# A change to a kernel

A Trainium2 kernel in raw Bass. Each change is traced through the code before it is run; then its result is given, and at the end why.

## The inputs

From the reference program:

~~~python
kernel_name = 'mk_xattn_ffn_d4_seqx_r8_967e8f'
~~~

The reference program's inputs, by name, type and shape:

~~~text
x: float32 [4, 256, 256]
ctx_2048: float32 [4, 512, 256]
itok_BxS_0_1023: int32 [4, 256]
L0_ffn_gate_w: float32 [256, 768]
L0_ffn_up_w: float32 [256, 768]
L0_ffn_down_w: float32 [768, 256]
L0_ffn_gate_scale: float32 [768]
L0_ffn_up_scale: float32 [768]
L0_ffn_down_scale: float32 [256]
L1_xattn_W_kvc: float32 [256, 64]
L1_xattn_W_dq: float32 [256, 96]
L1_xattn_W_uq: float32 [96, 2048]
L1_xattn_W_qr: float32 [96, 1024]
L1_xattn_W_uk: float32 [64, 2048]
L1_xattn_W_kr: float32 [64, 64]
L1_xattn_W_uv: float32 [64, 2048]
L1_xattn_W_o: float32 [2048, 256]
L1_ffn_router_w: float32 [256, 8]
L1_ffn_w_gate: float32 [8, 256, 128]
L1_ffn_w_up: float32 [8, 256, 128]
L1_ffn_w_down: float32 [8, 128, 256]
L1_ffn_sw_gate: float32 [256, 256]
L1_ffn_sw_up: float32 [256, 256]
L1_ffn_sw_down: float32 [256, 256]
L2_xattn_ln_w: float32 [256]
L2_xattn_ln_b: float32 [256]
L2_xattn_wq: float32 [2048, 256]
L2_xattn_wq_scale: float32 []
L2_xattn_q_in_scale: float32 [256]
L2_xattn_wqx: float32 [2048, 256]
L2_xattn_wqx_scale: float32 []
L2_xattn_qx_in_scale: float32 [256]
L2_xattn_wk: float32 [1024, 256]
L2_xattn_wk_scale: float32 []
L2_xattn_k_in_scale: float32 [256]
L2_xattn_wv: float32 [1024, 256]
L2_xattn_wv_scale: float32 []
L2_xattn_v_in_scale: float32 [256]
L2_xattn_w_kv_x: float32 [2048, 256]
L2_xattn_qln_w: float32 [128]
L2_xattn_qln_b: float32 [128]
L2_xattn_kln_w: float32 [128]
L2_xattn_kln_b: float32 [128]
L2_xattn_qxln_w: float32 [128]
L2_xattn_qxln_b: float32 [128]
L2_xattn_kxln_w: float32 [128]
L2_xattn_kxln_b: float32 [128]
L2_xattn_wproj: float32 [256, 4096]
L2_xattn_proj_w_scale: float32 []
L2_xattn_proj_in_scale: float32 []
L2_xattn_proj_smooth: float32 [4096]
L2_ffn_gate_w: float32 [256, 8]
L2_ffn_w1: float32 [8, 256, 1024]
L2_ffn_b1: float32 [8, 1024]
L2_ffn_w2: float32 [8, 1024, 256]
L2_ffn_b2: float32 [8, 256]
L2_ffn_wd: float32 [8, 256, 32]
L2_ffn_wu: float32 [8, 32, 256]
L2_ffn_sw1: float32 [256, 1024]
L2_ffn_sb1: float32 [1024]
L2_ffn_sw2: float32 [1024, 256]
L2_ffn_sb2: float32 [256]
L2_ffn_swd: float32 [256, 32]
L2_ffn_swu: float32 [32, 256]
L3_xattn_wq: float32 [256, 256]
L3_xattn_bq: float32 [256]
L3_xattn_wkv: float32 [512, 256]
L3_xattn_bkv: float32 [512]
L3_xattn_wp: float32 [256, 256]
L3_xattn_bp: float32 [256]
L3_ffn_gate_w: float32 [1024, 256]
L3_ffn_gate_b: float32 [1024]
L3_ffn_val_w: float32 [1024, 256]
L3_ffn_val_b: float32 [1024]
L3_ffn_out_w: float32 [256, 1024]
L3_ffn_out_b: float32 [256]
~~~

## The kernel

This version passes the check below. Parts that the changes do not touch are left out, as marked.

~~~python
import struct
from contextlib import ExitStack
import concourse.bass as bass
from concourse import mybir
P = 128
B, S, D = 4, 256, 256
SK = 512
T = B * S
DC = D // P
HALF = 512
NH = T // HALF
QT = S // P
# ... lines 13 to 18 left out
U32 = mybir.dt.uint32
# ... lines 20 to 29 left out
    def sbuf(self, name, shape, dtype=F32):
        return self.stack.enter_context(self.nc.sbuf_tensor(name, shape, dtype))
    def sem(self, name):
        self.semaphores.append(self.nc.alloc_semaphore(name))
        return self.semaphores[-1]
# ... lines 35 to 38 left out
class Steps:
    def __init__(self, engine, semaphore):
        self.engine, self.semaphore, self.count = engine, semaphore, 0
    def do(self, instruction):
        self.mark(instruction)
        self.engine.wait_ge(self.semaphore, self.count)
    def mark(self, instruction):
        instruction.then_inc(self.semaphore, 1)
        self.count += 1
        return self.count
# ... lines 49 to 51 left out
def load_rows(g, sp):
    sp.dma_start(g.xn[:].rearrange("p c t -> p (c t)"), g.dram["x_rows"]).then_inc(g.rows_in, 16)
    keys = g.ctx[:].rearrange("p c t -> p (c t)")
    for b in range(B):
        sp.dma_start(keys[:, b * 2 * SK:(b + 1) * 2 * SK], g.dram["ctx_rows"][b]).then_inc(g.keys_in[b], 16)
# ... lines 57 to 77 left out
def layer_norm(nc, g, name, src, dst, weight=None, bias=None, loads=(), scratch=None,
               before=None, between=None, beside=None, more=None, twice=False, early=None):
    with ExitStack() as stack:
        mem = Memory(nc, stack)
# ... lines 82 to 169 left out
GROUP = 4
GROUPS = B * H // GROUP
EIGHT = H // 2
# ... lines 173 to 179 left out
class Heads:
# ... lines 181 to 195 left out
        for part, slots in Q_SLOTS:
# ... lines 197 to 214 left out
    def load_rows(self, sp, half, tile, scratch):
        b, first = half // 2, half % 2 * EIGHT
        src = scratch[b].rearrange("r (c h s) -> (r c) h s", c=HR, h=H)[:, first:first + EIGHT, :]
        sp.dma_start(tile[0:ROWS6, b % 2, first:first + EIGHT, :], src).then_inc(self.half_in[half], 16)
def turned_attention(nc, g, mem, name, heads, values, finish, added=None, first=None, loads_after=None):
    RING = 2 * GROUP
# ... lines 221 to 240 left out
    with nc.Block() as block:
# ... lines 242 to 364 left out
        def _(pool):
# ... lines 366 to 371 left out
            for n in range(STEPS):
                if n < GROUPS:
                    part = lambda r: max_parts[:, n % 2, r * 2 * GROUP:(r + 1) * 2 * GROUP]
# ... lines 375 to 380 left out
                    nc.gpsimd.tensor_tensor(part(2), max_rest[:], part(1), ALU.subtract).then_inc(parted, 1)
# ... lines 382 to 386 left out
class Splitter:
    def __init__(self, nc, mem, name, jobs, rest, slots, stores=()):
        self.nc, self.jobs, self.rest, self.slots, self.stores = nc, jobs, rest, slots, stores
        self.first, self.second, self.rest_done, self.third, self.stored = (
            mem.sem(name + s) for s in ("_first", "_second", "_rest", "_third", "_stored"))
    def scalar_step(self, act, i):
        if i < len(self.jobs):
# ... lines 394 to 396 left out
            self.nc.scalar.copy(parts[0], src).then_inc(self.first, 1)
# ... lines 398 to 400 left out
    def subtract_step(self, engine, issue, i):
        if i < len(self.jobs):
            src, parts, _ = self.jobs[i]
            engine.wait_ge(self.first, i + 1)
# ... lines 405 to 418 left out
        for done, dst, src in self.stores:
# ... lines 420 to 423 left out
class ChannelRows:
# ... lines 425 to 447 left out
    def jobs(self, b):
        def job(src, parts, a, ready):
            return src[:, a:a + HALF], [parts[:, r, a:a + HALF] for r in range(3)], ready
        keys = lambda act: act.wait_ge(self.g.keys_in[b], 16)
# ... lines 452 to 454 left out
    def send_k(self, sp, half):
        b, h, rows = half // 2, half % 2 * EIGHT, slice(half % 2 * P // 2, (half % 2 + 1) * P // 2)
        for slot, (_, part) in enumerate(PARTS):
            sp.dma_start(self.heads.k[slot * HR:(slot + 1) * HR, b % 2, h:h + EIGHT, :],
                         self.k_parts[rows, part, 2 * b * HALF:(2 * b + 2) * HALF]).then_inc(self.heads.half_in[half], 16)
    def send_q(self, sp, half):
        b, h, rows = half // 2, half % 2 * EIGHT, slice(half % 2 * P // 2, (half % 2 + 1) * P // 2)
        for slot, (part, _) in enumerate(PARTS):
            sp.dma_start(self.heads.q[slot * HR:(slot + 1) * HR, b % 2, h:h + EIGHT, :],
                         self.q_parts[rows, part, b * HALF:(b + 1) * HALF]).then_inc(self.heads.half_in[half], 16)
# ... lines 465 to 496 left out
        nc, steps = self.nc, Steps(dve, self.prep)
# ... lines 498 to 533 left out
        nc, steps = self.nc, self.late_steps
# ... lines 535 to 549 left out
        mem = Memory(nc, stack)
# ... lines 551 to 584 left out
def fp8_ffn(nc, g, latent):
    F = 768
    FC = F // P
    RESTS = 2
    with ExitStack() as stack:
        mem = Memory(nc, stack)
# ... lines 591 to 605 left out
        h_first, h_second, h_rest, h_third = (mem.sem("f0_h" + s) for s in ("first", "second", "rest", "third"))
# ... lines 607 to 610 left out
        gate, up, down = view(0, DC), view(1, DC), view(2, FC)
# ... lines 612 to 742 left out
def stream(nc, mem, name, count, multiply, evacuate, banks, act_share=2, beside=None, stores_of=(), gathers=None):
# ... lines 744 to 750 left out
    with nc.Block() as block:
# ... lines 752 to 779 left out
        def _(dve):
            steps = Steps(dve, steps_sem)
# ... lines 782 to 787 left out
def copy_out(nc, act, dst, src, scale=None):
    if act:
        return nc.scalar.copy(dst, src) if scale is None else nc.scalar.mul(dst, src, scale)
    return nc.vector.tensor_copy(dst, src) if scale is None else nc.vector.tensor_scalar(dst, src, scale, None, ALU.mult)
# ... lines 792 to 794 left out
EDGE = WINDOW - 1
ENTRIES = SK + 2 * EDGE - 2
NEG = -1.0e30
class LatentPrep:
    HP, QC, KVC, R = H // 2, 96, 64, 64
    NT, NG = T // P, T // 8
# ... lines 801 to 803 left out
    def __init__(self, nc, g, stack):
        QC, KVC, R, NT, NG = self.QC, self.KVC, self.R, self.NT, self.NG
        self.nc, self.g = nc, g
        mem = Memory(nc, stack)
        self.mem = mem
# ... lines 809 to 811 left out
        self.index = mem.sbuf("la_index", [P, NT, TRIPLE], U32)
# ... lines 813 to 815 left out
        flat = self.heads_t[:].rearrange("p h t -> p (h t)")
        def part(first, rows, *shape):
# ... lines 818 to 830 left out
        self.rot, self.zeros = part(7 * T, P, 2, KC, R), part(7 * T + 512, EDGE, TRIPLE * P)
# ... lines 832 to 846 left out
        for to, source in ((self.wkv_t, "la_kvc_t"), (self.wkr, "la_kr"), (self.wkv[:, :, 0:self.KVC], "la_kvc")):
            sp.dma_start(to, dram[source]).then_inc(self.w_in, 16)
    def load(self, sp):
        dram = self.g.dram
        for to, source in ((self.uq, "la_uq"), (self.uk, "la_uk"), (self.uv, "la_uv"), (self.wo, "la_wo")):
            sp.dma_start(to, dram[source]).then_inc(self.folds_in, 16)
        for to, source in ((self.rot, "la_key_rot"), (self.seg_f.bitcast(I32), "la_seg"), (self.offsets, "la_offsets")):
            sp.dma_start(to, dram[source]).then_inc(self.tables_in, 16)
        for to, source in ((self.wq[:, :, self.KVC:], "la_qr"), (self.wdq, "la_dq"), (self.others[:], "la_others"),
                           (self.query_rot[:], "la_query_rot")):
# ... lines 857 to 859 left out
        for r in (0, ENTRIES - EDGE):
            sp.dma_start(edge(r), self.zeros.unsqueeze(1).to_broadcast([EDGE, B, TRIPLE * P])).then_inc(self.pads_in, 16)
    def store_rows(self, sp):
        sp.wait_ge(self.pads_in, 32)
        sp.wait_ge(self.roped, 4)
        for b in range(B):
            for i in range(TRIPLE):
                first = EDGE - i
# ... lines 868 to 871 left out
    def clear(self, pool):
        self.nc.gpsimd.memset(self.zeros, 0.0).then_inc(self.cleared, 1)
# ... lines 874 to 939 left out
    def rotate_rows(self, dve):
        v, rows, tmp, KVC, HR2, R = self.nc.vector, self.rows, self.tmp, self.KVC, self.HR2, self.R
# ... lines 942 to 945 left out
        part = lambda tile, a, w: tile[:, :, a:a + w].rearrange("p (b k) d -> p b k d", b=B)
# ... lines 947 to 951 left out
    def find_windows(self, dve, half):
        v, NT, NG, invalid, seg_f = self.nc.vector, self.NT, self.NG, self.invalid, self.seg_f
        of_group = seg_f[:, NT:]
        keys = invalid[:, :, 1:]
# ... lines 956 to 965 left out
        steps = self.steps
# ... lines 967 to 972 left out
def latent_attention(nc, g, latent):
    QC, KVC, R, HD = 96, 64, 64, 128
    SCALE = float((HD + R) ** -0.5)
    HP = H // 2
    NT = T // P
    QG = 8
    W = SLOTS_LA * QG
# ... lines 980 to 982 left out
    RING = 4
    HR2 = R // 2
    with ExitStack() as stack:
        mem = Memory(nc, stack)
        w_out, heads_t, mean, index, invalid = latent.w_out, latent.heads_t, latent.mean, latent.index, latent.invalid
        others, query_rot, wq, wdq = latent.others, latent.query_rot, latent.wq, latent.wdq
        with ExitStack() as inner:
# ... lines 990 to 993 left out
            def gather(pool, t):
                for i in range(TRIPLE):
                    nc.gpsimd.indirect_dma_start(
                        out=gathered[:, t % RING, i * TRIPLE:(i + 1) * TRIPLE, :].rearrange("p k d -> p (k d)"), out_offset=None,
                        in_=g.key_windows.rearrange("b r i d -> (b r) (i d)"),
                        in_offset=bass.IndirectOffsetOnAxis(ap=index[:, t, i:i + 1], axis=0)).then_inc(gathered_in[t % RING], 16)
# ... lines 1000 to 1007 left out
            with ExitStack() as prep:
# ... lines 1009 to 1022 left out
                def evacuate(steps, i, bank, act):
                    h, n = divmod(i, NH)
                    first, place = n * HALF // QG, h % 2 * HP + h // 2
# ... lines 1026 to 1054 left out
            with nc.Block() as block:
# ... lines 1056 to 1189 left out
                def _(pool):
                    p = nc.gpsimd
                    steps = Steps(pool, pool_steps)
                    for t in range(NT):
                        rope = gathered[:, t % RING, :, KVC:]
                        rot = lambda part, a, w: query_rot[:, part, t % QT, a:a + w].unsqueeze(1).to_broadcast([P, WINDOW, w])
# ... lines 1196 to 1225 left out
def add_to_x(nc, g, mem, name, multiply, column=None):
    def evacuate(steps, i, bank, act):
        c, n = divmod(i, NH)
        dst = g.x[:, c, n * HALF:(n + 1) * HALF]
# ... lines 1230 to 1233 left out
E_N = 8
def gate(nc, g, mem, name, router, extra, capacity=None, beside=None, results=None):
    NT = T // P
# ... lines 1237 to 1239 left out
    else:
        comb_t, index, token_weight, indexed = results
    with ExitStack() as stack:
# ... lines 1243 to 1255 left out
        before = lmem.sbuf(name + "_gbefore", [P, P], BF16)
# ... lines 1257 to 1268 left out
        with nc.Block() as block:
            @block.gpsimd
            def _(pool):
                steps = Steps(pool, made)
                steps.do(nc.gpsimd.iota(place[:], pattern=[[1, E_N]], base=-E_N, channel_multiplier=0,
                                        allow_small_or_imprecise_dtypes=True))
                steps.do(nc.gpsimd.memset(before[:], 1.0))
                steps.do(nc.gpsimd.affine_select(out=before[:], in_=before[:], compare_op=ALU.is_gt, fill=0.0,
                                                 base=0, pattern=[[1, P]], channel_multiplier=-1))
                steps.do(nc.gpsimd.memset(comb[:], extra))
                steps.do(nc.gpsimd.memset(ones16[:], 1.0))
                if capacity is not None:
                    steps.do(nc.gpsimd.iota(row_of[:], pattern=[[capacity, 2], [2 * capacity, E_N]], base=-2 * capacity * E_N,
                                            channel_multiplier=0, allow_small_or_imprecise_dtypes=True))
# ... lines 1283 to 1291 left out
            def _(pe):
                for t in range(NT):
                    for c in range(DC):
                        last = nc.tensor.matmul(g.bank[0][:, t * E_N:(t + 1) * E_N], g.xn[:, c, t * P:(t + 1) * P],
# ... lines 1296 to 1328 left out
            def _(dve):
                steps = Steps(dve, steps_done)
# ... lines 1331 to 1364 left out
                else:
# ... lines 1366 to 1376 left out
                    v.tensor_copy(index[:], index_f[:]).then_inc(indexed, 1)
# ... lines 1378 to 1403 left out
        def evacuate(steps, i, bank, act):
            e, n = divmod(i, NH)
            return copy_out(nc, act, combined[:, e, n * HALF:(n + 1) * HALF], bank[:])
        stream(nc, mem, name + "_spread", E1 * NH, multiply, evacuate, g.bank)
    return combined
class QuantWeights:
# ... lines 1410 to 1412 left out
    def __init__(self, nc, g, stack):
        self.nc, self.g = nc, g
        mem = Memory(nc, stack)
# ... lines 1416 to 1445 left out
        jobs = [(self.flat(raw, q4, c), [parts[:, r, c, q4 * HALF:(q4 + 1) * HALF] for r in range(3)], None)
# ... lines 1447 to 1450 left out
    def flat(self, raw, q4, c):
# ... lines 1452 to 1462 left out
    def prepare(self, dve):
        v, g = self.nc.vector, self.g
        steps = Steps(dve, self.prepared)
# ... lines 1466 to 1486 left out
    def activate(self, act):
        for i, (raw, s, q4, c) in enumerate(self.blocks):
            act.wait_ge(self.turned, i + 1)
            self.nc.scalar.mul(self.flat(raw, q4, c), self.g.bank[4 + i % 4][:], self.w_col[:, s, c:c + 1]).then_inc(self.centred, 1)
# ... lines 1491 to 1497 left out
def swiglu_mixture(nc, g, quant):
    N = E_N + 2
    with ExitStack() as stack:
        mem = Memory(nc, stack)
# ... lines 1502 to 1508 left out
        layer_norm(nc, g, "ln_f1", g.x, g.xn, loads=[(router[:], g.dram["f1_router"])] + quant.small(), more=load_more)
# ... lines 1510 to 1514 left out
        with nc.Block() as block:
            @block.tensor
            def _(pe):
                def up(i):
# ... lines 1519 to 1521 left out
                    for j in range(2):
                        wt = w[:, e, j, :].rearrange("p (c h) -> p c h", c=DC)
                        for c in range(DC):
                            last = nc.tensor.matmul(g.bank[2 * (i % 2) + j][:], wt[:, c, :],
                                                    g.xn[:, c, n * HALF:(n + 1) * HALF], start=(c == 0), stop=(c == DC - 1))
                    last.then_inc(up_done, 1)
                def down(i):
# ... lines 1529 to 1535 left out
                for i in range(NH * N + 2):
                    if i < NH * N:
                        up(i)
                    if i >= 2:
                        down(i - 2)
# ... lines 1541 to 1571 left out
CAPACITY = int(T * 1.25 / E_N)
SLOTS = 2 * CAPACITY
EXPERT_ROWS = E_N * SLOTS
def gelu_mixture(nc, g, ternary, early):
    F = 1024
    FC = F // P
    R = 32
    N = E_N + 1
    NT = T // P
    SC = -(-SLOTS // P)
    FULL = SLOTS // P
    LAST = SLOTS - FULL * P
    assert SLOTS <= HALF and 0 < LAST < P
    J = FC + 1
    rows = lambda j: P if j < FC else R
    slot_rows = lambda c: P if c < FULL else LAST
    with ExitStack() as stack:
        mem = Memory(nc, stack)
        router = mem.sbuf("f2_router", [P, DC, E_N])
        b1 = mem.sbuf("f2_b1", [P, N, FC])
        b2 = mem.sbuf("f2_b2", [N, D])
        wd = mem.sbuf("f2_wd", [P, N, DC, R])
# ... lines 1594 to 1600 stand in the diff
        def blank_rows(sp):
            sp.wait_ge(zeroed, 1)
# ... lines 1603 to 1609 stand in the diff
            (w1[:, 0], g.dram["f2_w1"][E_N]), (w2[:, 0], g.dram["f2_w2"][E_N])])
        shared_hid = mem.sbuf("f2_shared_hid", [P, 4, HALF])
# ... lines 1612 to 1618 stand in the diff
        class Shared:
            items = [(j, n) for j in range(J) for n in range(NH)]
            def up(self, pe, i):
                j, n = self.items[i]
                if i >= 2:
                    pe.wait_ge(shared_gelu, i - 1)
                for c in range(DC):
                    wt = w1[:, 0, c, j * P:(j + 1) * P] if j < FC else wd[:, E_N, c, :]
                    last = nc.tensor.matmul(g.bank[2 + i % 2][0:rows(j), :], wt, g.xn[:, c, n * HALF:(n + 1) * HALF],
                                            start=(c == 0), stop=(c == DC - 1))
                last.then_inc(shared_made, 1)
            def down(self, pe, i):
# ... lines 1631 to 1639 left out
            def multiply(self, pe, half):
                n = len(self.items)
                for i in range(n // 2) if half == 0 else range(n // 2, n + 2):
                    if i < n:
                        self.up(pe, i)
                    if i >= 2:
                        self.down(pe, i - 2)
# ... lines 1647 to 1652 left out
                    nc.scalar.activation(shared_hid[0:rows(j), i % 4, :], g.bank[2 + i % 2][0:rows(j), :], ACT.Gelu,
                                         bias=bias).then_inc(shared_gelu, 1)
            def prepare(self, dve):
                pass
# ... lines 1657 to 1663 stand in the diff
                        nc.gpsimd.indirect_dma_start(
# ... lines 1665 to 1681 stand in the diff
        returned = [mem.sem(f"f2_returned{t}") for t in range(NT)]
        made, act_read, dve_read, weighed, summed, x_done = (
            mem.sem("f2_" + s) for s in ("made", "act_read", "dve_read", "weighed", "summed", "xadd"))
        TOTAL_AT = 3
# ... lines 1686 to 1688 left out
        for e in range(E_N):
            plan += [("up", e, j) for j in range(J)]
            plan += [("total", e, 0)] if e == TOTAL_AT else []
            plan += front(e + 1) if e + 1 < E_N else []
            plan += [("down", e, c) for c in range(SC)]
# ... lines 1694 to 1696 left out
        bank = lambda item: g.bank[place[item] % 4]
        def on_act(item):
            kind, _, k = item
            return kind in ("up", "weight", "key") or kind == "turn" and k % 2 == 1
        def is_read(item):
            before = plan[:place[item] + 1]
# ... lines 1703 to 1720 stand in the diff
                    sp.dma_start(arrived[0:LAST, e % 2, FULL, :],
                                 g.sent[first + FULL * P:first + SLOTS]).then_inc(rows_in[e % 2], 16)
                sp.wait_ge(sent, 16 * 2 * NT)
                fetch(0)
                fetch(1)
                for e in range(E_N):
                    if e >= 2:
# ... lines 1728 to 1733 stand in the diff
                        sp.wait_ge(ternary.bias_steps, ternary.BIAS_STEPS)
# ... lines 1735 to 1743 stand in the diff
                def bank_free(item):
                    if place[item] >= 4:
                        pe.wait_ge(*is_read(plan[place[item] - 4]))
                def up_weight(e, j, c):
                    return w1[:, weights(e), c, j * P:(j + 1) * P] if j < FC else wd[:, e, c, :]
                def turn(e):
                    pe.wait_ge(rows_in[e % 2], 32 * (e // 2 + 1))
                    for c in range(DC):
                        item = ("turn", e, c)
                        bank_free(item)
                        for k in range(SC):
                            r = slot_rows(k)
                            last = nc.tensor.transpose(bank(item)[:, k * P:k * P + r], arrived[0:r, e % 2, k, c * P:(c + 1) * P],
                                                       g.ident[0:r, 0:r])
                        last.then_inc(made, 1)
                def up(e):
                    pe.wait_ge(w_in[weights(e)], 32 * (e // 2 + 1))
                    for c in range(DC):
                        pe.wait_ge(*is_read(("turn", e, c)))
                    for j in range(J):
                        item = ("up", e, j)
                        bank_free(item)
                        for c in range(DC):
                            last = nc.tensor.matmul(bank(item)[0:rows(j), 0:SLOTS], up_weight(e, j, c), gathered[:, c, :],
                                                    start=(c == 0), stop=(c == DC - 1))
                        last.then_inc(made, 1)
                def down(e):
                    pe.wait_ge(*is_read(("up", e, J - 1)))
                    for c in range(SC):
                        item = ("down", e, c)
                        bank_free(item)
                        for j in range(J):
                            wt = w2[:, weights(e), j, :] if j < FC else wu[:, e, :]
                            last = nc.tensor.matmul(bank(item)[0:slot_rows(c), 0:D],
                                                    hid[0:rows(j), j, c * P:c * P + slot_rows(c)], wt,
# ... lines 1779 to 1785 left out
                for e in range(E_N):
                    up(e)
                    if e == TOTAL_AT:
                        item = ("total", e, 0)
                        bank_free(item)
                        ternary.total(pe, bank(item)).then_inc(made, 1)
                    if e + 1 < E_N:
                        turn(e + 1)
                    down(e)
                def key(i):
                    item = ("key", E_N, i)
                    bank_free(item)
                    early.make_key(pe, i, bank(item)).then_inc(made, 1)
                for j in range(2):
                    item = ("weight", E_N, j)
                    bank_free(item)
                    early.turn_weight(pe, j, bank(item)).then_inc(made, 1)
                for i in range(KEYS_FIRST):
                    key(i)
                for t in range(NT):
                    n, at = divmod(t * P, HALF)
                    pe.wait_ge(weighed, 2 * t + 2)
                    for c in range(DC):
                        last = nc.tensor.matmul(g.bank[4 + 2 * n + c][:, at:at + P], of_token[:, t, 0, c * P:(c + 1) * P],
# ... lines 1810 to 1814 left out
            def _(act):
                for item in plan:
# ... lines 1817 to 1820 left out
                    if kind == "turn":
                        nc.scalar.copy(gathered[:, k, :], bank(item)[:, 0:SLOTS]).then_inc(act_read, 1)
                    elif kind == "weight":
                        early.copy_weight(k, bank(item)).then_inc(act_read, 1)
                    elif kind == "key":
                        early.add_bias(k, bank(item)).then_inc(act_read, 1)
                        act.wait_ge(*is_read(item))
                        if k == 0:
                            act.wait_ge(ternary.steps_done, ternary.STEPS_OF_SUM + ternary.PIECES * ternary.PASSES)
                        early.splitter.scalar_step(act, k)
                    else:
                        bias = b1[:, e, k:k + 1] if k < FC else 0.0
                        nc.scalar.activation(hid[0:rows(k), k, :], bank(item)[0:rows(k), 0:SLOTS], ACT.Gelu,
                                             bias=bias).then_inc(act_read, 1)
                early.splitter.scalar_step(act, DC * B)
            @block.vector
            def _(dve):
                summed_pieces = rounded_passes = 0
                for item in plan:
# ... lines 1840 to 1843 left out
                    if kind == "total":
                        ternary.take_total(dve, bank(item)).then_inc(dve_read, 1)
                        dve.wait_ge(*is_read(item))
                        ternary.invert_gamma(dve)
# ... lines 1848 to 1856 stand in the diff
                        ternary.sum_step(dve, summed_pieces)
                        summed_pieces += 1
                    if e > TOTAL_AT or e == TOTAL_AT and kind == "down":
                        if rounded_passes < ternary.PIECES * ternary.PASSES:
                            ternary.round_step(dve, rounded_passes)
                            rounded_passes += 1
                    if item == ("down", E_N - 2, SC - 1):
                        early.round_weights(dve)
                split = lambda i: early.splitter.subtract_step(dve, nc.vector, i)
                split(0)
                split(1)
# ... lines 1868 to 1874 stand in the diff
                    nc.vector.scalar_tensor_tensor(out=of_token[:, t, 0, :], in0=of_token[:, t, 0, :],
                                                   scalar=token_weight[:, t, 0:1], in1=of_token[:, t, 1, :],
                                                   op0=ALU.mult, op1=ALU.add).then_inc(weighed, 1)
                dve.wait_ge(summed, NT)
                for n in range(NH):
                    for c in range(DC):
                        dst = g.x[:, c, n * HALF:(n + 1) * HALF]
                        nc.vector.tensor_tensor(dst, dst, g.bank[4 + 2 * n + c][:], ALU.add).then_inc(x_done, 1)
# ... lines 1883 to 1896 stand in the diff
    steps.do(v.tensor_scalar(grid.bitcast(U16), low.bitcast(U16), 0x7F80, None, ALU.bitwise_and))
    steps.do(v.tensor_scalar(grid, grid, 2.0 ** -6, 1.5 * 2.0 ** 20, ALU.max, ALU.mult))
class Grids:
# ... lines 1900 to 1905 left out
        self.low_made, self.steps, self.rounded = mem.sem("qa_low_made"), mem.sem("qa_grid_steps"), mem.sem("qa_rounded")
        self.stepped = 0
    def scale(self, act, j):
# ... lines 1909 to 1911 left out
        for c in range(DC):
            self.nc.scalar.mul(self.low[:, j % 2, c], self.g.xn[:, c, n * HALF:(n + 1) * HALF],
                               self.quant.in_recip[:, s, c:c + 1]).then_inc(self.low_made, 1)
    def round(self, dve, j, piece):
# ... lines 1916 to 1918 left out
        if piece == 0:
# ... lines 1920 to 1922 left out
            steps = Steps(dve, self.steps)
# ... lines 1924 to 1926 left out
        elif piece == 1:
# ... lines 1928 to 1931 left out
        else:
            dve.wait_ge(self.steps, self.stepped)
            dst = self.g.xn[:, :, half] if s == self.quant.QX else self.xq[:, s, :, half]
            v.tensor_tensor(dst, self.wide[:], grid, ALU.subtract).then_inc(self.rounded, 1)
    def wait(self, pe, s, n):
        pe.wait_ge(self.rounded, self.jobs.index((s, n)) + 1)
class Values:
    def __init__(self, count, multiply, dst):
        self.count, self.multiply, self.dst = count, multiply, dst
    def __call__(self, i, bank):
        return self.multiply(i, bank)
def head_rows(nc, g, mem, name, count, project, dst, column, values, beside=None, grids=None):
# ... lines 1944 to 2009 left out
def head_rows_by_four(nc, g, mem, name, count, project, dst, column, values, quant, act_copies=(), beside=None):
# ... lines 2011 to 2114 left out
def attention_rows(nc, g, mem, name, tiles, segments, score, product, evacuate, prepare, finish, tiles_per_out,
                   project_out, add_out, load_more=None):
    W = SK // segments
# ... lines 2118 to 2128 left out
    with nc.Block() as block:
# ... lines 2130 to 2159 left out
        def _(dve):
            for i in range(tiles + 5):
# ... lines 2162 to 2167 left out
                if 1 <= i <= tiles:
# ... lines 2169 to 2172 left out
                    for s in range(segments):
                        part = probs[:, t % 3, s * W:(s + 1) * W]
                        nc.vector.tensor_scalar(part, part, sums[:, t % 4, s:s + 1], None, ALU.mult).then_inc(divided, 1)
# ... lines 2176 to 2218 left out
def quantized_attention(nc, g, quant):
# ... lines 2220 to 2223 left out
    with ExitStack() as stack:
        mem = Memory(nc, stack)
# ... lines 2226 to 2230 left out
        with quant.self_part as first:
            fmem = Memory(nc, first)
# ... lines 2233 to 2238 left out
            layer_norm(nc, g, "ln_a2", g.x, g.xn, weight=ln[:, 0, :], bias=ln[:, 1, :], twice=True,
                       loads=[(wp, g.dram["qa_wproj"][:, 0:H])])
            def split_out_weights(mem, name, wp, parts, rest):
                flat = wp.rearrange("p h d -> p (h d)")
                return Splitter(nc, mem, name, [(flat[:, a:a + HALF], [parts[:, r, a:a + HALF] for r in range(3)], None)
# ... lines 2244 to 2349 left out
        with ExitStack() as second:
# ... lines 2351 to 2375 left out
            def evacuate(steps, i, bank, act):
                raw, dst, q4, c, scaled = centred[i]
                return copy_out(nc, act, dst[:, c, q4 * HALF:(q4 + 1) * HALF], bank[:],
                                w_col[:, QX, c:c + 1] if scaled else None)
            stream(nc, smem, "qa_cross_centred", len(centred), multiply, evacuate, g.bank)
            for n in range(NH):
                with ExitStack() as hs:
                    hmem = Memory(nc, hs)
                    def project_q(i, bank):
                        for c in range(DC):
                            last = nc.tensor.matmul(bank[:], wqx[:, c, i * HD:(i + 1) * HD], g.xn[:, c, n * HALF:(n + 1) * HALF],
# ... lines 2387 to 2434 left out
NT = T // P
def to_tokens(nc, g, mem, name, src, dst, chunks):
    def multiply(i, bank):
        for r in range(4):
            t, c = divmod(4 * i + r, chunks)
# ... lines 2440 to 2446 stand in the diff
        t4, c = divmod(i, chunks)
        for r in range(min(4, tiles)):
            last = nc.tensor.transpose(bank[:, r * P:(r + 1) * P], src[:, 4 * t4 + r, c * P:(c + 1) * P], g.ident[:])
        return last
    def evacuate(steps, i, bank, act):
        t4, c = divmod(i, chunks)
        w = min(4, tiles) * P
        return copy_out(nc, act, dst[:, c, t4 * HALF:t4 * HALF + w], bank[:, 0:w])
    stream(nc, mem, name, max(1, tiles // 4) * chunks, multiply, evacuate, g.bank)
# ... lines 2456 to 2465 left out
def int8_attention(nc, g, ternary, early):
    HD = 16
    V_FIRST, V_ALL = 8, B * KC
    with ExitStack() as stack:
        mem = Memory(nc, stack)
# ... lines 2471 to 2473 left out
        bias, heads = early.bias, early.heads
# ... lines 2475 to 2480 left out
        with ExitStack() as prep:
# ... lines 2482 to 2493 left out
            layer_norm(nc, g, "ln_a3", g.x, g.xn, loads=[(wv_t[:], g.dram["ia_wv"]), (v_bias[:], g.dram["ia_v_bias"])],
                       beside=clear_values, more=load_keys)
            to_tokens(nc, g, mem, "ia_tok", g.xn, tokens, DC)
# ... lines 2497 to 2506 left out
            with nc.Block() as block:
# ... lines 2508 to 2517 left out
                def _(dve):
                    int8_round_trip(nc, Steps(dve, rounded), tokens[:], NT, D, stat)
            to_features(nc, g, mem, "ia_feat", tokens, g.xn, NT, DC)
# ... lines 2521 to 2524 left out
            with nc.Block() as block:
# ... lines 2526 to 2535 left out
                def _(pe):
                    for i in range(NH * DC):
                        n, o = divmod(i, DC)
                        for c in range(DC):
                            last = nc.tensor.matmul(g.bank[i][:], early.wq_t[:, c, o * P:(o + 1) * P],
                                                    g.xn[:, c, n * HALF:(n + 1) * HALF], start=(c == 0), stop=(c == DC - 1))
# ... lines 2542 to 2553 left out
                def _(dve):
# ... lines 2555 to 2559 left out
                    first = v_heads(0, V_FIRST)
                    nc.vector.tensor_tensor(first, first, heads_of(v_bias[:]).unsqueeze(1).to_broadcast([P, V_FIRST, H, HD]),
# ... lines 2562 to 2595 left out
        turned_attention(nc, g, amem, "ia", heads, values, finish, first=Prelude())
        attention.close()
        token_tail(nc, g, tokens, stat, early.wp_t, ternary)
class Int8Early:
# ... lines 2600 to 2608 left out
    def work_in(self, mem, ternary, k, rest):
        raw = ternary.space[:].rearrange("p (j c d) -> p j c d", j=4, c=DC)
        self.wq, self.wp, self.wk_t = raw[:, 0], raw[:, 1], raw[:, 2]
        self.k_parts = ternary.w[:].rearrange("p j f -> p (j f)").bitcast(BF16).rearrange("p (r b x) -> p r b x", r=3, b=B)
        self.k = k
        self.jobs = [(k[i], [self.k_parts[:, r, i // DC, i % DC * SK:(i % DC + 1) * SK] for r in range(3)], None)
                     for i in range(DC * B)]
        self.splitter = Splitter(self.nc, mem, "ia_split_k", self.jobs, rest, 3)
    def load(self, sp):
        for to, source in ((self.wq, "ia_wq"), (self.wp, "ia_wp"), (self.wk_t, "ia_wk"), (self.bias[:], "ia_bias")):
            sp.dma_start(to, self.g.dram[source]).then_inc(self.loaded, 16)
    def round_weights(self, dve):
        dve.wait_ge(self.loaded, 4 * 16)
        steps = Steps(dve, self.rounded)
# ... lines 2623 to 2649 left out
class TernaryWeights:
    F = 1024
    FC = F // P
# ... lines 2653 to 2665 left out
    def work_in(self, mem):
        R = self.BIAS_ROWS
        self.w = mem.sbuf("f3_w", [P, 3, DC * self.F])
        self.sums = mem.sbuf("f3_sums", [P, self.STEPS_OF_SUM])
        self.gamma_r = mem.sbuf("f3_gamma_r", [P, 3])
        self.space = mem.sbuf("f3_bias", [P, 2 * self.F])
        self.bias = self.space[0:R].rearrange("p (j h) -> p j h", j=2)
        self.bias_part = mem.sbuf("f3_bias_part", [R, 2, self.F], BF16)
        self.part_of = mem.sbuf("f3_part_of", [R, 3])
# ... lines 2675 to 2701 left out
    def round_step(self, dve, n):
# ... lines 2703 to 2711 left out
        elif step == 1:
            done = v.tensor_scalar(w, w, ROUND, 1.0, ALU.subtract, ALU.min)
        else:
            dst = self.out[:, half * self.F:(half + 1) * self.F] if j == 2 else self.up[:, half, j * self.F:(j + 1) * self.F]
            done = v.tensor_scalar(dst, w, -1.0, None, ALU.max)
# ... lines 2717 to 2733 stand in the diff
                                             ALU.mult, ALU.mult))
            steps.do(nc.gpsimd.tensor_tensor(dst, dst, self.bias_part[:], ALU.add))
def token_tail(nc, g, tokens, stat, wp_t, weights):
    F, FC = weights.F, weights.FC
# ... lines 2738 to 2740 left out
    with ExitStack() as stack:
        mem = Memory(nc, stack)
        o_t = g.xn[:].rearrange("p c t -> p (c t)").rearrange("p (t c q) -> p t c q", c=DC, q=P)
# ... lines 2744 to 2773 left out
        h_shifted, h_rounded, h_turned, h_copied, down_done, y_done = (
            mem.sem("tt_" + s) for s in ("h_shifted", "h_rounded", "h_turned", "h_copied", "down", "y_done"))
        small = mem.sem("tt_small")
        half_of = lambda hn: slice(hn * HT, (hn + 1) * HT)
        with nc.Block() as block:
# ... lines 2779 to 2785 left out
            def _(pool):
                steps = Steps(pool, prepared)
# ... lines 2788 to 2790 left out
                parts = Steps(pool, parted)
                for hn in range(NH):
# ... lines 2793 to 2798 left out
                    for first, n in ((0, 3), (3, 2), (5, 1)):
                        parts.do(nc.gpsimd.tensor_copy(column(first, n), wide(n)))
                        if n > 1:
                            parts.do(nc.gpsimd.tensor_tensor(rest.unsqueeze(2), rest.unsqueeze(2), column(first, 1), ALU.subtract))
# ... lines 2803 to 2808 left out
            def _(pe):
# ... lines 2810 to 2864 left out
                def down(t):
# ... lines 2866 to 2882 left out
                for t in range(NT + 2):
# ... lines 2884 to 2887 left out
                    if t >= 2:
                        down(t - 2)
            @block.scalar
            def _(act):
# ... lines 2892 to 2922 left out
                for t in range(NT + 2):
                    if t == 1:
                        for later in range(HT, NT):
                            copy_x(later)
# ... lines 2927 to 2941 left out
            def _(dve):
                v = nc.vector
                steps = Steps(dve, small)
# ... lines 2945 to 3023 left out
def build(nc, dram, stages):
    with ExitStack() as stack:
        mem = Memory(nc, stack)
# ... lines 3027 to 3029 left out
        g.xn = mem.sbuf("x_normed", [P, DC, T])
# ... lines 3031 to 3037 left out
        g.psum = stack.enter_context(nc.psum_tensor("bank", [P, 8, HALF], F32))
        g.bank = [g.psum[:, i, :] for i in range(8)]
        g.x_loaded, g.ctx_loaded, g.stored = mem.sem("x_loaded"), mem.sem("ctx_loaded"), mem.sem("stored")
# ... lines 3041 to 3048 stand in the diff
        g.x_loaded_later = stages[0] == "a0"
        setup(nc, g)
        if "a0" in stages:
# ... lines 3052 to 3064 left out
        early = Int8Early(nc, g, mem)
        gelu_mixture(nc, g, weights, early)
        int8_attention(nc, g, weights, early)
# ... lines 3068 to 3070 left out
def lay_out(inputs):
# ... lines 3072 to 3078 left out
    o["x_rows"] = by_channel(x).transpose(1, 0, 2).reshape(P, -1)
# ... lines 3080 to 3083 left out
    o["f0_scales"] = np.concatenate([a["L0_ffn_gate_scale"].reshape(-1, P).T, a["L0_ffn_up_scale"].reshape(-1, P).T,
                                     a["L0_ffn_down_scale"].reshape(-1, P).T], axis=1)
    HD, KVC, QC, R = 128, 64, 96, 64
# ... lines 3087 to 3099 left out
    twice = lambda first, second: by_place(np.concatenate([first, second], axis=1))
    o["la_key_rot"] = np.stack([twice(cos, cos), twice(-sin, sin)], axis=1)
    o["la_query_rot"] = np.stack([twice(cos, cos), twice(sin, -sin)], axis=1)[:, :, 0:QT]
    seg = a["itok_BxS_0_1023"].reshape(-1)
    o["la_seg"] = np.concatenate([seg.reshape(T // P, P).T, np.tile(seg.reshape(T // 8, 8).T, (H, 1))], axis=1)
# ... lines 3105 to 3113 left out
    o["f1_w"] = np.stack([chunk_e(gates), chunk_e(ups), downs.transpose(1, 0, 2)], axis=2)
# ... lines 3115 to 3125 left out
    o["qa_ln"] = np.stack([col(q2("ln_w")), col(q2("ln_b"))], axis=1)
    o["qa_in_scale"] = np.stack([col(q2(n + "_in_scale")) for n in ("q", "k", "v", "qx")], axis=1)
    scalars = np.stack([q2(n) for n in ("wq_scale", "wk_scale", "wv_scale", "wqx_scale", "proj_w_scale", "proj_in_scale")])
    o["qa_w_scale"] = np.broadcast_to(scalars, (P, 6))
    o["qa_head_ln"] = np.stack([np.stack([q2(n + s) for n in ("qln", "kln", "qxln", "kxln")], axis=1) for s in ("_w", "_b")], axis=1)
# ... lines 3131 to 3133 left out
    o["qa_part_of"] = np.stack(part_of, axis=1).astype(np.float32)
# ... lines 3135 to 3143 left out
    o["ia_bias"] = np.concatenate([col(q3("bq")[spread_rows]), col(q3("bkv")[:D][spread_rows]), col(q3("bp"))], axis=1)
# ... lines 3145 to 3151 left out
def kernel(**inputs):
# ... lines 3153 to 3158 left out
    dram = {name: nc.dram_tensor(f"in_{name}", a.shape, _mybir.dt.from_np(a.dtype), kind="ExternalInput").ap()
            for name, a in arrays.items()}
    dram["out"] = nc.dram_tensor("out_x", (T, D), F32, kind="ExternalOutput").ap()
# ... lines 3162 to 3164 left out
~~~

## The check

Each version is built for the chip and then run in the instruction-level simulator with its race detector on. The run must end, and the outputs must be finite and agree with the reference within bounds. A version can fail by a data race, a semaphore race, a deadlock, NaN or inf, wrong values, a read of memory that it has not written, or a refusal by the build. The simulator fills memory that was never written with NaN and refuses most reads of bytes that still belong to an earlier tile. The race detector takes semaphore waits and drains, with what follows from them, as order. Queue order serves between TensorE's matmuls and transposes, except in the row-tile case below; on another engine it does not order a compute instruction's write after an earlier compute instruction's read, whatever the distance. It also counts as data races, when nothing orders them, two engines on one PSUM bank and 32-partition quadrant, reads included; two matmuls from different row tiles of one tiling mode into one bank and quadrant; and two Pool instructions in which different Q7 cores both read or both write the same 16 partitions, the cores being counted from each operand's start partition. A wait on an engine's compute instruction covers its earlier compute instructions. Most reads of SBUF or PSUM bytes last written under another tensor's name are refused, padding included.

## Change 1, to the kernel above

~~~diff
--- before.py
+++ after.py
@@ -1594,7 +1594,7 @@
         wu = mem.sbuf("f2_wu", [R, N, D])
         w1 = mem.sbuf("f2_w1", [P, 2, DC, F])
         w2 = mem.sbuf("f2_w2", [P, 2, FC, D])
-        zeros = mem.sbuf("f2_zeros", [P, EXPERT_ROWS * D // P // 4])
+        zeros = mem.sbuf("f2_zeros", [P, EXPERT_ROWS * (D + 1) // P // 4])
         zeroed, blank = mem.sem("f2_zeroed"), mem.sem("f2_blank")
         def clear(pool):
             nc.gpsimd.memset(zeros[:], 0.0).then_inc(zeroed, 1)
@@ -1603,7 +1603,6 @@
             flat = g.sent.rearrange("(a p r) d -> a p (r d)", a=4, p=P)
             for a in range(4):
                 sp.dma_start(flat[a], zeros[:]).then_inc(blank, 16)
-            sp.dma_start(g.made_rows[EXPERT_ROWS:], zeros[0:1, 0:D]).then_inc(blank, 16)
         layer_norm(nc, g, "ln_f2", g.x, g.xn, beside=clear, more=blank_rows, loads=[
             (router[:], g.dram["f2_router"]), (b1[:], g.dram["f2_b1"]), (b2[:], g.dram["f2_b2"]),
             (wd[:], g.dram["f2_wd"]), (wu[:], g.dram["f2_wu"]),
@@ -1612,7 +1611,9 @@
         comb_t = mem.sbuf("f2_comb_t", [N, T])
         index = mem.sbuf("f2_index", [P, NT, 2], U32)
         token_weight = mem.sbuf("f2_token_weight", [P, NT, 2])
-        x_rows = mem.sbuf("f2_x_rows", [P, NT, D])
+        x_rows = mem.sbuf("f2_x_rows", [P, NT, D + 1])
+        numbered, placed, token_blank, offset_made = (
+            mem.sem("f2_" + s) for s in ("numbered", "placed", "token_blank", "offset_made"))
         indexed, sent = mem.sem("f2_indexed"), mem.sem("f2_sent")
         shared_made, shared_gelu, shared_scaled, shared_done = (
             mem.sem("f2_shared_" + s) for s in ("made", "gelu", "scaled", "done"))
@@ -1657,7 +1658,10 @@
             def send(self, pool):
                 nc.gpsimd.tensor_scalar(w2[:, 0], w2[:, 0], 0.2, None, ALU.mult).then_inc(shared_scaled, 1)
                 nc.gpsimd.tensor_scalar(wu[:, E_N], wu[:, E_N], 0.2, None, ALU.mult).then_inc(shared_scaled, 1)
-                pool.wait_ge(blank, 16 * 5)
+                pool.wait_ge(blank, 16 * 4)
+                nc.gpsimd.iota(x_rows[:, :, D], pattern=[[2 * P, NT]], base=2, channel_multiplier=2,
+                               allow_small_or_imprecise_dtypes=True).then_inc(numbered, 1)
+                pool.wait_ge(numbered, 1)
                 pool.wait_ge(indexed, 1)
                 for t in range(NT):
                     for k in range(2):
@@ -1665,17 +1669,19 @@
                             out=g.sent, out_offset=bass.IndirectOffsetOnAxis(ap=index[:, t, k:k + 1], axis=0),
                             in_=x_rows[:, t, :], in_offset=None, bounds_check=EXPERT_ROWS - 1,
                             oob_is_err=False).then_inc(sent, 16)
-        to_tokens(nc, g, mem, "f2_tokens", g.xn, x_rows, DC)
+        to_tokens(nc, g, mem, "f2_tokens", g.xn, x_rows[:, :, 0:D], DC)
         gate(nc, g, mem, "f2", router, 0.2, capacity=CAPACITY, beside=Shared(), results=(comb_t, index, token_weight, indexed))
         hid = mem.sbuf("f2_hid", [P, J, SLOTS])
-        arrived = mem.sbuf("f2_arrived", [P, 2, SC, D])
+        arrived = mem.sbuf("f2_arrived", [P, 2, SC, D + 1])
+        to_row = mem.sbuf("f2_to_row", [P, E_N, SC], U32)
+        offset = mem.sbuf("f2_offset", [P, SC])
         gathered = mem.sbuf("f2_gathered", [P, DC, SLOTS])
         y = mem.sbuf("f2_y", [P, 2, SC, D])
         of_token = mem.sbuf("f2_of_token", [P, NT, 2, D])
         ternary.work_in(mem)
         free = [w[:, 1].rearrange("p c f -> p (c f)") for w in (w1, w2)]
         keys = [free[i // 4][:, i % 4 * HALF:(i % 4 + 1) * HALF] for i in range(DC * B)]
-        early.work_in(mem, ternary, keys, arrived[:].rearrange("p e c d -> p (e c d)").rearrange("p (s h) -> p s h", h=HALF))
+        early.work_in(mem, ternary, keys, arrived[:].rearrange("p e c d -> p (e c d)")[:, 0:2 * SC * D].rearrange("p (s h) -> p s h", h=HALF))
         w_in = [mem.sem("f2_w_in0"), mem.sem("f2_w_in1")]
         rows_in = [mem.sem("f2_rows_in0"), mem.sem("f2_rows_in1")]
         rows_out = [mem.sem("f2_rows_out0"), mem.sem("f2_rows_out1")]
@@ -1703,18 +1709,13 @@
             return (act_read if on_act(item) else dve_read), sum(on_act(k) == on_act(item) for k in before)
         is_made = lambda item: (made, place[item] + 1)
         weights = lambda e: (e + 1) % 2
-        def send_back(sp, e):
-            sp.wait_ge(*is_read(("down", e, SC - 1)))
-            first = e * SLOTS
-            sp.dma_start(g.made_rows[first:first + FULL * P].rearrange("(c p) d -> p c d", p=P),
-                         y[:, e % 2, 0:FULL, :]).then_inc(rows_out[e % 2], 16)
-            sp.dma_start(g.made_rows[first + FULL * P:first + SLOTS], y[0:LAST, e % 2, FULL, :]).then_inc(rows_out[e % 2], 16)
         with nc.Block() as block:
             @block.sync
             def _(sp):
                 def fetch(e):
                     if e >= 2:
                         sp.wait_ge(*is_made(("turn", e - 2, DC - 1)))
+                        sp.wait_ge(placed, 2 * (e - 1))
                     first = e * SLOTS
                     sp.dma_start(arrived[:, e % 2, 0:FULL, :],
                                  g.sent[first:first + FULL * P].rearrange("(c p) d -> p c d", p=P)).then_inc(rows_in[e % 2], 16)
@@ -1728,6 +1729,10 @@
                         sp.wait_ge(*is_made(("down", e - 2, SC - 1)))
                     sp.dma_start(w1[:, weights(e)], g.dram["f2_w1"][e]).then_inc(w_in[weights(e)], 16)
                     sp.dma_start(w2[:, weights(e)], g.dram["f2_w2"][e]).then_inc(w_in[weights(e)], 16)
+                    if e == 0:
+                        flat = g.token_rows[2:].rearrange("(a p r) d -> a p (r d)", a=4, p=P)
+                        for a in range(4):
+                            sp.dma_start(flat[a], zeros[:, 0:2 * T // P // 4 * D]).then_inc(token_blank, 16)
                     if e == 1:
                         ternary.load(sp)
                     if e == E_N - 1:
@@ -1735,9 +1740,11 @@
                         early.load(sp)
                     if e + 1 < E_N and e >= 1:
                         fetch(e + 1)
-                    if e >= 1:
-                        send_back(sp, e - 1)
-                send_back(sp, E_N - 1)
+                for r in range(2):
+                    sp.wait_ge(rows_out[r], 16 * SC * E_N // 2)
+                for t in range(NT):
+                    first = 2 + 2 * t * P
+                    sp.dma_start(of_token[:, t], g.token_rows[first:first + 2 * P].rearrange("(p k) d -> p k d", k=2)).then_inc(returned[t], 16)
                 early.store_keys(sp)
             @block.tensor
             def _(pe):
@@ -1848,9 +1855,15 @@
                         continue
                     if kind == "turn":
                         nc.vector.tensor_copy(gathered[:, k, :], bank(item)[:, 0:SLOTS]).then_inc(dve_read, 1)
+                        if e == 0:
+                            dve.wait_ge(offset_made, 3)
+                        nc.vector.tensor_tensor(to_row[:, e, 0:FULL], arrived[:, e % 2, 0:FULL, D], offset[:, 0:FULL],
+                                                ALU.add).then_inc(placed, 1)
+                        nc.vector.tensor_tensor(to_row[0:LAST, e, FULL:SC], arrived[0:LAST, e % 2, FULL:SC, D],
+                                                offset[0:LAST, FULL:SC], ALU.add).then_inc(placed, 1)
                     else:
                         if k == 0 and e >= 2:
-                            dve.wait_ge(rows_out[e % 2], 32 * (e // 2))
+                            dve.wait_ge(rows_out[e % 2], 16 * SC * (e // 2))
                         r = slot_rows(k)
                         nc.vector.tensor_copy(y[0:r, e % 2, k, :], bank(item)[0:r, 0:D]).then_inc(dve_read, 1)
                     if kind == "down" and 1 <= e < TOTAL_AT and summed_pieces < ternary.STEPS_OF_SUM:
@@ -1868,7 +1881,7 @@
                 for t in range(NT):
                     if t + 2 <= DC * B:
                         split(t + 2)
-                    dve.wait_ge(returned[t], 32)
+                    dve.wait_ge(returned[t], 16)
                     nc.vector.tensor_scalar(of_token[:, t, 1, :], of_token[:, t, 1, :], token_weight[:, t, 1:2], None,
                                             ALU.mult).then_inc(weighed, 1)
                     dve.wait_ge(weighed, 2 * t + 1)
@@ -1883,14 +1896,24 @@
             @block.gpsimd
             def _(pool):
                 ternary.clear_bias(pool)
-                ternary.spread_bias(pool)
-                for r in range(2):
-                    pool.wait_ge(rows_out[r], 32 * E_N // 2)
-                for t in range(NT):
-                    for k in range(2):
+                steps = Steps(pool, offset_made)
+                steps.do(nc.gpsimd.memset(offset[:, 0:1], 0.0))
+                steps.do(nc.gpsimd.memset(offset[:, 1:], 1.0))
+                steps.do(nc.gpsimd.memset(offset[0:CAPACITY - P, 1:2], 0.0))
+                pool.wait_ge(token_blank, 16 * 4)
+                for e in range(E_N):
+                    pool.wait_ge(placed, 2 * (e + 1))
+                    for c in range(SC):
+                        pool.wait_ge(*is_read(("down", e, c)))
+                        r = slot_rows(c)
                         nc.gpsimd.indirect_dma_start(
-                            out=of_token[:, t, k, :], out_offset=None, in_=g.made_rows,
-                            in_offset=bass.IndirectOffsetOnAxis(ap=index[:, t, k:k + 1], axis=0)).then_inc(returned[t], 16)
+                            out=g.token_rows, out_offset=bass.IndirectOffsetOnAxis(ap=to_row[0:r, e, c:c + 1], axis=0),
+                            in_=y[0:r, e % 2, c, :], in_offset=None, bounds_check=2 * T + 1,
+                            oob_is_err=False).then_inc(rows_out[e % 2], 16)
+                    if e == TOTAL_AT:
+                        ternary.spread_bias(pool, 0)
+                    if e == TOTAL_AT + 1:
+                        ternary.spread_bias(pool, 1)
 def fp8_grid(nc, steps, low, grid):
     v = nc.vector
     steps.do(v.tensor_scalar(low, low, 448.0, -448.0, ALU.min, ALU.max))
@@ -2440,7 +2463,8 @@
             last = nc.tensor.transpose(bank[:, r * P:(r + 1) * P], src[:, c, t * P:(t + 1) * P], g.ident[:])
         return last
     def evacuate(steps, i, bank, act):
-        return copy_out(nc, act, dst[:].rearrange("p t f -> p (t f)")[:, i * HALF:(i + 1) * HALF], bank[:])
+        n = 4 // chunks
+        return copy_out(nc, act, dst[:, n * i:n * (i + 1), :], bank[:].rearrange("p (t f) -> p t f", t=n))
     stream(nc, mem, name, NT * chunks // 4, multiply, evacuate, g.bank)
 def to_features(nc, g, mem, name, src, dst, tiles, chunks):
     def multiply(i, bank):
@@ -2717,17 +2741,17 @@
         done.then_inc(self.steps_done, 1)
     def clear_bias(self, pool):
         self.nc.gpsimd.memset(self.up[:, DC, :], 0.0).then_inc(self.bias_steps, 1)
-    def spread_bias(self, pool):
+    def spread_bias(self, pool, later):
         nc, R = self.nc, self.BIAS_ROWS
         pool.wait_ge(self.loaded, 16 * 6)
         pool.wait_ge(self.gamma_made, 2)
         pool.wait_ge(self.bias_steps, 1)
         steps = Steps(pool, self.bias_steps)
-        steps.count = 1
+        steps.count = (1, 7)[later]
         dst = self.up[0:R, DC, :].rearrange("p (j h) -> p j h", j=2)
-        for j in range(2):
+        for j in range(2) if later == 0 else ():
             steps.do(nc.gpsimd.tensor_scalar(self.bias[:, j], self.bias[:, j], 1.0, self.gamma_r[0:R, j:j + 1], ALU.mult, ALU.mult))
-        for part in range(3):
+        for part in (range(1), range(1, 3))[later]:
             steps.do(nc.gpsimd.tensor_copy(self.bias_part[:], self.bias))
             steps.do(nc.gpsimd.tensor_tensor(self.bias, self.bias, self.bias_part[:], ALU.subtract))
             steps.do(nc.gpsimd.tensor_scalar(self.bias_part[:], self.bias_part[:], 1.0, self.part_of[:, part:part + 1],
@@ -3041,8 +3065,8 @@
         g.setup_steps = mem.sem("setup_steps")
         g.q_scratch = nc.dram_tensor("q_scratch", (B, STACK, HR * H * S), BF16).ap()
         g.key_windows = nc.dram_tensor("key_windows", (B, ENTRIES, TRIPLE, P), F32).ap()
-        g.sent = nc.dram_tensor("sent_rows", (EXPERT_ROWS, D), F32).ap()
-        g.made_rows = nc.dram_tensor("made_rows", (EXPERT_ROWS + 1, D), F32).ap()
+        g.sent = nc.dram_tensor("sent_rows", (EXPERT_ROWS, D + 1), F32).ap()
+        g.token_rows = nc.dram_tensor("token_rows", (2 * T + 2, D), F32).ap()
         g.k_scratch = nc.dram_tensor("k_scratch", (B, STACK, HR * H * SK), BF16).ap()
         g.rows_in = mem.sem("rows_in")
         g.keys_in = [mem.sem(f"keys_in{b}") for b in range(B)]
~~~

### Trace

1. The hunks in order:
- `zeros` grows from 1280 to 1285 floats per partition; the blanking DMA of `g.made_rows` goes.
- `x_rows` gets a 257th column; semaphores `numbered`, `placed`, `token_blank`, `offset_made` are added.
- `send` waits for 64 on `blank` and writes token numbers by `iota`.
- `to_tokens` gets a slice; `arrived` gets a 257th column; `to_row` and `offset` are new; the splitter's `rest` view is cut.
- `send_back` goes; `fetch` also waits on `placed`; SP blanks `g.token_rows`, and at the end reads it into `of_token`.
- DVE computes `to_row`; the `rows_out` and `returned` counts change.
- Pool scatters `y` to `g.token_rows` in place of gathering, and `spread_bias` is split in two.
- `to_tokens` evacuates through a 3-D view; the DRAM shapes change.

2. Shapes. T=1024 and E_N=8 give CAPACITY=160, SLOTS=320, EXPERT_ROWS=2560, SC=3, FULL=2, LAST=64. For `g.sent`, 2560/(4*128)=5 rows of 257, or 1285 floats, which equals the width of `zeros`. For `g.token_rows[2:]`, 2048/(4*128)=4 rows of 256, or 1024 floats, which equals `2*T//P//4*D`. All rows read later are therefore blanked. `blank` now has four increments of 16 and the wait is `16 * 4`.

3. Does `to_tokens` still put data in the same places? With chunks=2, n=2. Trip i=0 fills tokens 0:2 and i=3 fills 6:8. The bank is viewed as [P,2,256], and `t, c = divmod(4 * i + r, chunks)` fills it in that order. The sliced `x_rows` and the whole `tokens` both take three indices. It closes.

4. Token numbers. `iota(x_rows[:, :, D], pattern=[[2 * P, NT]], base=2, channel_multiplier=2` gives 2+256t+2p: 2 at the first and 2048 at the last, exact in fp32. Its output is SBUF, legal for Pool. `pool.wait_ge(numbered, 1)` stands before the scatters that read the column. The other 256 columns come from the earlier `to_tokens` stream, on disjoint bytes. A scattered row is 257 floats on both sides.

5. Does `offset` match the choice k? `row_of` has `[[capacity, 2], [2 * capacity, E_N]]`, so slots 0 to 159 are k=0 and 160 to 319 are k=1. Column 0 covers slots 0 to 127: offset 0. Column 1 covers 128 to 255: partitions 0 to 31 have 0, the others 1, as `offset[0:CAPACITY - P, 1:2]` sets. Column 2 has 1. A filled slot goes to 2+2*token+k, at most 2049, within `bounds_check=2 * T + 1`. An empty slot goes to row 0 or 1. The three memsets go through `steps.do`, so the overlapping one is waited for; DVE waits for `offset_made` 3.

6. `to_row` on DVE. Its two instructions follow the turn with k=0, which DVE handles since `on_act` takes odd k. The turn's `made` follows PE's wait on `rows_in`, so the fetched bytes have landed, if the left-out lines at the head of the DVE loop wait for `made` as the copy of the bank needs. The fp32 sum into U32 is an integer. LAST=64 rows of column 2 are fetched, and exactly those are read. The unread part of `to_row` is not used, because the scatter takes `to_row[0:r, e, c:c+1]`.

7. Is `arrived` overwritten too soon? `fetch(2)` waits for `placed` 2, after e=0's two instructions; `fetch(7)` waits for 12, after e=5. The counts fit. At the end the splitter reuses `arrived` as `rest`: 1536 of its 1542 floats, three slots of 512, under the same name. Could DVE's write of `rest` race with DVE's own earlier read of the number column? Queue order alone does not serve. PE waits before key 0 for the read of the bank's item four places back, which is `down(7,1)` in the printed PE order: downs 0, 1, 2, weights 0, 1, key 0. That DVE copy comes after expert 7's `placed` instructions, and a wait on it covers them. Then `made` leads to ACT, ACT's `first` follows, and `subtract_step` waits on `first`. This chain orders the write.

8. The scatter of `y`. Pool waits `placed` for 2(e+1) and the DVE read of each `down` item, so the indices and rows are ready. Each e adds 3*16=48 to `rows_out[e % 2]`. Before e=2, DVE waits for 48 on `rows_out[0]`; only e=0's DMAs can have counted, since those of e=2 need DVE's later copies. e=6 waits for 144. SP's final wait is 16*3*8/2=192, the full total. No smaller partial count is mistaken.

9. Order on `g.token_rows`. SP's blanking has four increments and Pool waits for 64 before any scatter. SP reads only after both totals of 192. The rows read begin at 2, so the dummy rows are never read. `returned[t]` gets one increment of 16, and DVE waits for 16. The view `(p k) d -> p k d` restores token and choice; dropped choices read the blank zeros as the old extra row gave.

10. Do scatters collide? Real rows are unique, one per token and choice. Empty slots repeat rows 0 and 1, inside one DMA and between e=0 and e=1, whose scatters have no wait between them. The Trainium skill, under "DMA: Bandwidth & Descriptors", says a repeated index keeps one writer's data and that DMAs on one queue are unordered. The value is harmless, because nothing reads those rows. Whether the detector resolves each index and counts two writes of a dummy row as a race is not settled by the code. The scatters to `g.sent` are also unordered, but their accepted rows are distinct, so they rule out only a detector that counts the whole destination as written. This point stays open.

11. Deadlock. DVE at e=0 waits for three memsets that follow only `clear_bias`. Pool's first scatter waits for SP's blanking in its e=0 trip, which precedes any need for Pool's later work. DVE at e=2 needs Pool's e=0 scatters, which need DVE's e=0 work. `spread_bias(0)` follows e=3, after the total that makes gamma; `spread_bias(1)` follows e=4. SP's wait for `BIAS_STEPS` gates `early.load`, which `if e == E_N - 1` places late; `load` at e=1 has supplied the inputs. SP reads `token_rows` before `early.store_keys`, and no printed Pool or DVE step before `returned` needs those stores. No cycle appears.

12. `spread_bias` counts. One from `clear_bias`, two scalings, four steps per part: 1+2+4=7, which is the `later` start. Parts 1 and 2 then bring it to 15. `self.bias` and `self.bias_part` carry on in the same Pool order with waits, so the result is unchanged.

13. Removed work. `send_back` took with it SP's waits on `down` reads. The weight buffers keep `is_made(("down", e - 2, SC - 1))`, and `y` is now guarded by `rows_out`. `zeros` is written once and only read after. SBUF growth is about 200 bytes per partition, too small for a sum.

14. Forecast: every real value path, count and reuse closes. The riskiest new access with a closing line is the scatter of `y`, closed by `pool.wait_ge(*is_read(("down", e, c)))` and the `rows_out` waits. The remaining doubt is a data race over the dummy rows, possible but not shown. The version is expected to pass.

Verdict before the run: it passes the check (chance of passing: 66 in 100).

### Result

The version failed with a data race.

~~~text
RaceCondition: Single-core race (core 0)
WRITE(token_rows) without proper synchronization with prior op WRITE(token_rows) that updates f2_rows_out0 to 16, but this WRITE only waited on f2_rows_out0 >= 0. Both are SDMA packets (numbered per (queue, engine) ring, over the whole run, in the order their producers registered them): prior is packets on SWDGE queue 0 (qPoolDynamic) engines 8,9,10,11,12,13,14,15 (#40 on engine 0); current is packets on SWDGE queue 0 (qPoolDynamic) engines 0,1,2,3,4,5,6,7 (#41 on engine 0): the two DMAs spray these bytes over their engines differently (or the simulator does not know which engine moves which b [cut]
Prior Instruction I-18518 :  PL DMACopy out=[dt.float32@token_rows_set:[[256, 2050], [1, 256]]] in=[dt.float32@f2_y_set:[[1536, 128], [1, 256]], dt.uint32@f2_to_row_set:[[24, 128], [1, 1]], R[Pool_val_2049_18516]] queue=qPoolDynamic mode=Copy oob_is_err=False cce_op=AluOpType.bypass single_packet=False ant_dge_precooked=False  update:S[f2_rows_out0]+=16
Current Instruction I-18522 :  PL DMACopy out=[dt.float32@token_rows_set:[[256, 2050], [1, 256]]] in=[dt.float32@f2_y_set+256:[[1536, 128], [1, 256]], dt.uint32@f2_to_row_set+1:[[24, 128], [1, 1]], R[Pool_val_2049_18520]] queue=qPoolDynamic mode=Copy oob_is_err=False cce_op=AluOpType.bypass single_packet=False ant_dge_precooked=False  update:S[f2_rows_out0]+=16
~~~

## Trying a fix

Step 10 left this open. I-18518 and I-18522 are expert 0's scatters for c=0 and c=1, both adding to f2_rows_out0; the collision is on dummy rows of token_rows. Empty slots need indices above bounds_check, so that they write nothing; the index arithmetic supplies that without ordering every scatter.

~~~diff
--- before.py
+++ after.py
@@ -1660,5 +1660,5 @@
                 nc.gpsimd.tensor_scalar(wu[:, E_N], wu[:, E_N], 0.2, None, ALU.mult).then_inc(shared_scaled, 1)
                 pool.wait_ge(blank, 16 * 4)
-                nc.gpsimd.iota(x_rows[:, :, D], pattern=[[2 * P, NT]], base=2, channel_multiplier=2,
+                nc.gpsimd.iota(x_rows[:, :, D], pattern=[[2 * P, NT]], base=-2 * T, channel_multiplier=2,
                                allow_small_or_imprecise_dtypes=True).then_inc(numbered, 1)
                 pool.wait_ge(numbered, 1)
@@ -1898,7 +1898,7 @@
                 ternary.clear_bias(pool)
                 steps = Steps(pool, offset_made)
-                steps.do(nc.gpsimd.memset(offset[:, 0:1], 0.0))
-                steps.do(nc.gpsimd.memset(offset[:, 1:], 1.0))
-                steps.do(nc.gpsimd.memset(offset[0:CAPACITY - P, 1:2], 0.0))
+                steps.do(nc.gpsimd.memset(offset[:, 0:1], 2.0 * T + 2.0))
+                steps.do(nc.gpsimd.memset(offset[:, 1:], 2.0 * T + 3.0))
+                steps.do(nc.gpsimd.memset(offset[0:CAPACITY - P, 1:2], 2.0 * T + 2.0))
                 pool.wait_ge(token_blank, 16 * 4)
                 for e in range(E_N):
~~~

A filled slot still gets 2+2*token+k, because -2*T+2*token plus 2*T+2+k gives it exactly in fp32. An empty slot holds 0 and gets 2050 or 2051, above the bound 2049, so it is dropped. All rows still written are distinct. No semaphore count or space changes. The risks are a scatter whose indices are all dropped, a detector that counts the whole destination, and a later fault that this race hid. Chance of passing: 82 in 100.

The patched version passed the check.

The run confirms that dropping the empty slots removes the race, and that the scatters need no wait among themselves. The patched version was not run on a chip. The patch cures the fault: the colliding writes are no longer issued, and no order is added. It gives up only the use of rows 0 and 1 of `token_rows` as dummies, which now stay allocated unused. No other place needs mending.

## Why change 1 failed

Two DMA writes of the same bytes are not ordered by their queue, even when they are on one queue: within a ring a write is not ordered after an earlier write, and nothing is ordered across engines. Before the change, `send_back` gave each expert its own rows of `made_rows`, and Pool only gathered from them. After it, the empty slots of several scatters name rows 0 and 1 of `token_rows`, and Pool issues the three scatters of one expert with no completion wait between them. SP reads only from row 2 and real rows are unique, so by the code a chip would return the same output (not run).

The trace in hindsight. Step 10 found the hazard but closed nothing, and step 14 still forecast a pass. Step 10 said the repeats occur "inside one DMA and between e=0 and e=1". That omits the reported kind of pair, two scatters of one expert, and e=1 against e=2: DVE's wait before e=2 covers only `rows_out[0]`.

Its own evidence also pointed the other way. Scatters to `g.sent` are unordered and their accepted rows distinct, which suggests that the checker resolves rows, and the pass of the patched version agrees. Such a checker sees row 0 written twice. First-choice slots number 8*160=1280 against at most 1024 first choices, so at least 256 slots aim at row 0, while one scatter has at most 128 rows. That shows without any router values that at least two scatters name row 0. Which two they are depends on the routing.

Step 10 argued from "nothing reads those rows". That settles the values, while the check counts two unordered writes whether or not anyone reads them. Step 8 counted `rows_out` totals correctly for the reuse of `y` and for SP's read, but did not ask what orders one scatter after the next.

To carry over. Where indirect scatters send unused slots to a dummy row, count how many separate DMAs can name that row and look for a completion wait between each pair, or, with `oob_is_err=False` as here, give those slots an index beyond the bounds check so that they write nothing. A row that is never read still counts as a write-write race for this check.
